# A change to a kernel

A Trainium2 kernel in raw Bass. Each change is traced through the code before it is run; then its result is given, and at the end why.

## The inputs

The reference program's inputs, by name, type and shape:

~~~text
x: float32 [16, 128, 256]
ctx_1024: float32 [16, 128, 256]
mask_BxS2_ff1: float32 [16, 128]
L0_xattn_Wq: float32 [256, 256]
L0_xattn_bq: float32 [256]
L0_xattn_Wk: float32 [256, 256]
L0_xattn_bk: float32 [256]
L0_xattn_Wv: float32 [256, 256]
L0_xattn_bv: float32 [256]
L0_xattn_Wo: float32 [256, 256]
L0_xattn_bo: float32 [256]
L0_ffn_Wr: float32 [256, 8]
L0_ffn_rb: float32 [8]
L0_ffn_W1: float32 [8, 256, 512]
L0_ffn_W2: float32 [8, 512, 256]
L0_ffn_W3: float32 [8, 256, 512]
L0_ffn_Ws1: float32 [256, 512]
L0_ffn_Ws2: float32 [512, 256]
L0_ffn_Ws3: float32 [256, 512]
L1_xattn_Wq: float32 [256, 256]
L1_xattn_bq: float32 [256]
L1_xattn_Wk: float32 [256, 256]
L1_xattn_bk: float32 [256]
L1_xattn_Wv: float32 [256, 256]
L1_xattn_bv: float32 [256]
L1_xattn_Wo: float32 [256, 256]
L1_xattn_bo: float32 [256]
L1_ffn_router_weight: float32 [16, 256]
L1_ffn_e_bias: float32 [16]
L1_ffn_gate_w: float32 [16, 128, 256]
L1_ffn_up_w: float32 [16, 128, 256]
L1_ffn_down_w: float32 [16, 256, 128]
L1_ffn_sh_gate_w: float32 [256, 256]
L1_ffn_sh_up_w: float32 [256, 256]
L1_ffn_sh_down_w: float32 [256, 256]
~~~

## The kernel

This version passes the check below. Parts that the changes do not touch are left out, as marked.

~~~python
from contextlib import ExitStack
import numpy as np
import concourse.bass as bass
from concourse import mybir
B, S, D = 16, 128, 256
HEADS, HD = 16, 16
P = 128
KT = D // P
BLK = 4
NBLK = B // BLK
TOK = B * S
N = BLK * S
GRP = 4
NG = HEADS // GRP
VW = 32
# ... lines 16 to 19 left out
LOGIT_SCALE = 1.0 / 16.0
ROUTE_SCALE = 2.5
TILE = 256
TILES = (TOK * TOP0 + E0 * (TILE - 1)) // TILE
XW = D + 2
SHARED = UNITS - 2
BIG = 3.3895313892515355e38
def program(nc, x, ctxT, maskrow, tab_in, ident_in, aw, ab, arow, rw, rrow, fw, sort_in, empty_in, sorted_x, summed, out):
# ... lines 28 to 30 left out
    AX = mybir.AxisListType
    ds = bass.ds
    ctx = ExitStack()
    with ctx:
        def sb(stack, name, shape, dt):
            return stack.enter_context(nc.sbuf_tensor(name, shape, dt))
        def sem(name):
            return ctx.enter_context(nc.semaphore(name))
# ... lines 39 to 44 left out
        ident = sb(ctx, "ident", [P, P], F32)
# ... lines 46 to 66 left out
        NE, TOPS = [E0, E1], [TOP0, TOP1]
# ... lines 68 to 71 left out
        logit = sb(ctx, "logit", [P, B, E1], F32)
# ... lines 73 to 95 left out
        pick = sb(at, "pick", [P, GRP, P], BF16)
# ... lines 97 to 117 left out
        xs = sb(ft, "xs", [P, 2, 2, XW], F32)
        xsT_hi = sb(ft, "xsT_hi", [P, 2, KT, TILE], F32R)
        xsT_lo = sb(ft, "xsT_lo", [P, 2, KT, TILE], F32R)
        act_sb = sb(ft, "act_sb", [P, 2, N], F32)
        hid = sb(ft, "hid", [P, 2, N], F32)
        xn_all = sb(ft, "xn_all", [P, B, XW], F32)
        hid_hi = sb(ft, "hid_hi", [P, 2, 2, N], F32R)
        hid_lo = sb(ft, "hid_lo", [P, 2, 2, N], F32R)
# ... lines 126 to 132 left out
        hit = sb(ft, "hit", [P, B, E0], F32)
# ... lines 134 to 139 left out
        place_w = sb(ft, "place_w", [P, 2, B], F32)
        tile_w = sb(ft, "tile_w", [P, TILES, 2], F32)
# ... lines 142 to 144 left out
        bank = [ctx.enter_context(nc.psum_tensor(f"bank{i}", [P, 512], F32)) for i in range(8)]
# ... lines 146 to 159 left out
        LN = {n: sem(n) for n in ("ln_stat", "ln_var", "ln_std", "ln_rstd", "ln_xn", "ln_T", "ln_hi", "ln_lo")}
# ... lines 161 to 167 left out
        RT = {n: sem(n) for n in ("rprod", "rT", "rturn", "rcopy", "rfun_in", "rfun")}
        TS = stage_sems(["const_in", "const", "pick", "rank", "idx", "scatter", "tlabel", "w_in0", "w_in1",
                         "w_in2", "w_in3", "w_hi", "w_lo",
                         "x_in0", "x_in1", "xT", "xhi", "xlo", "up", "act", "hid", "hhi", "hlo", "down", "ycopy",
                         "y_out0", "y_out1", "add"], "tile")
# ... lines 173 to 206 left out
        STEPS = 2 * NBLK
        def step_no(it, ls):
            return it * STEPS + ls
        def tile_no(it, ls, j, J):
            return it * (STEPS * J) + (ls * J + j)
        def unit_bank(l, m, item):
            if l == 0 and m == 0:
                return {K0: 4, K1: 5, Q0: 6, Q1: 7, V0: 2, V1: 3}[item]
# ... lines 215 to 222 stand in the diff
            def load_x(n):
                sp.dma_start(xres[:, BLK * n:BLK * (n + 1), :],
                             x[BLK * n:BLK * (n + 1)].rearrange("b s d -> s b d")).then_inc(s_x[n], 16)
            sp.dma_start(ctx_raw[:], ctxT[:, :, 0:N]).then_inc(AT[0]["ctx_in"], 16)
            sp.dma_start(aw_raw[:, 0, :], aw[0][:, W_FROM[0][W_ORDER[0][0]], :]).then_inc(AT[0]["aw_in0"], 16)
            load_x(0)
            sp.dma_start(ident[:], ident_in).then_inc(s_ident, 16)
# ... lines 230 to 246 left out
            for l in range(2):
# ... lines 248 to 284 left out
                if l == 0:
# ... lines 286 to 289 left out
                    def tile_x(it, q):
                        j = it * 2 + q
                        if isinstance(it, int) and it == 0:
# ... lines 293 to 298 stand in the diff
                    sp.wait_ge(TS["scatter"], 16 * 2 * B)
                    tile_x(0, 0)
                    tile_x(0, 1)
                    sp.wait_ge(f["acc"], STEPS * BLK)
# ... lines 303 to 308 left out
                    continue
# ... lines 310 to 320 left out
        def _(pool):
            def add_bias(m, n, bo, a):
                pool.wait_ge(LN["ln_xn"], 4 * (NBLK * m + n) + 4)
                rows = xres[:, BLK * n:BLK * (n + 1), :]
                nc.gpsimd.tensor_tensor(rows, rows, bo[:].unsqueeze(1).to_broadcast([P, BLK, D]),
                                        ALU.add).then_inc(a["xbo"], 1)
            def split_unit(f, it, par, W):
                pool.wait_ge(f[f"w_in{par}"], it * 16 + 16)
                raw = w_raw[:, par, 0:W]
                nc.gpsimd.tensor_tensor(w_hi[par][:, 0:W], raw, zero_col[:].to_broadcast([P, W]),
                                        ALU.subtract).then_inc(f["w_hi"], 1)
                pool.wait_ge(f["w_hi"], it * 2 + par + 1)
                nc.gpsimd.tensor_tensor(w_lo[par][:, 0:W], w_raw[:, par, 0:W],
                                        w_hi[par][:, 0:W].bitcast(F32), ALU.subtract).then_inc(f["w_lo"], 1)
            def context_low(a, m):
                pool.wait_ge(a["ctx_hi"], m + 1)
                nc.gpsimd.tensor_tensor(ctx_lo[:], ctx_raw[:], ctx_hi[:].bitcast(F32),
                                        ALU.subtract).then_inc(a["ctx_lo"], 1)
            def sorting():
# ... lines 340 to 346 stand in the diff
                    elif j > 1:
                        pool.wait_ge(TS["w_lo"], 2 * j + h - 3)
                    nc.gpsimd.indirect_dma_start(
                        out=w_raw4[2 * (j % 2) + h], out_offset=None, in_=fw[0].rearrange("u p c -> (u p) c"),
                        in_offset=bass.IndirectOffsetOnAxis(ap=w_idx[:, h, j:j + 1], axis=0),
                        bounds_check=2 * E0 * P - 1, oob_is_err=True).then_inc(TS[f"w_in{2 * (j % 2) + h}"], 16)
# ... lines 353 to 362 stand in the diff
                    for b in range(B):
                        nc.gpsimd.indirect_dma_start(
# ... lines 365 to 370 stand in the diff
                    nc.gpsimd.tensor_copy(tile_w[:, j, :], xs[:, j % 2, :, D + 1]).then_inc(TS["tlabel"], 1)
                    nc.gpsimd.tensor_copy(tile_to[:, j, :], number).then_inc(TS["tlabel"], 1)
                def tile_sum(j):
                    pool.wait_ge(TS["ycopy"], j + 1)
                    pool.wait_ge(TS["tlabel"], 3 + 2 * j + 2)
                    if j:
                        pool.wait_ge(TS[f"y_out{(j - 1) % 2}"], 32 * ((j - 1) // 2 + 1))
                    for c in range(2):
                        nc.gpsimd.indirect_dma_start(
                            out=summed, out_offset=bass.IndirectOffsetOnAxis(ap=tile_to[:, j, c:c + 1], axis=0),
                            in_=y_sb[:, j % 2, c, :], in_offset=None, bounds_check=TOK + TILE, oob_is_err=True,
                            compute_op=ALU.add).then_inc(TS[f"y_out{j % 2}"], 16)
# ... lines 383 to 399 left out
            for l in range(2):
# ... lines 401 to 411 left out
                def three_parts(b):
# ... lines 413 to 415 left out
                    parts = low_col[:, b % 2, :].rearrange("p (r c) -> p r c", r=NG)
# ... lines 417 to 469 left out
        def _(act):
# ... lines 471 to 476 left out
            def normal(m, n):
                act.wait_ge(LN["ln_rstd"], 2 * (NBLK * m + n) + 2)
                for t in range(BLK):
                    dst = xn_all[:, BLK * n + t, 0:D] if m % 2 else xn[:, n % 2, t, :]
                    nc.scalar.activation(dst, xres[:, BLK * n + t, :], ACT.Identity, bias=shift[:, n, t:t + 1],
                                         scale=rstd[:, n, t:t + 1]).then_inc(LN["ln_xn"], 1)
            def high(m, n, halves=range(KT)):
                for k in halves:
                    act.wait_ge(LN["ln_T"], 2 * (NBLK * m + n) + k + 1)
                    nc.scalar.activation(xT_hi[:, k, N * n:N * (n + 1)], bank[ln_bank(m, n, k)][:],
                                         ACT.Copy).then_inc(LN["ln_hi"], 1)
            def router_copy(l, n):
                rows = slice(0, 2 * NE[l])
# ... lines 490 to 496 stand in the diff
                if s == 2 and isinstance(it, int) and it == 0:
                    act.wait_ge(FF[0]["y"], STEPS * 2)
                elif not (isinstance(it, int) and it == 0):
                    act.wait_ge(TS["down"], it * 4 + s - 3)
                nc.scalar.activation(w_hi4[s][:], w_raw4[s], ACT.Copy).then_inc(TS["w_hi"], 1)
            def tile_rows_high(it, q):
                act.wait_ge(TS["xT"], it * 2 + (q + 1))
                if not (isinstance(it, int) and it == 0):
                    act.wait_ge(TS["up"], it * 4 + (2 * q - 2))
                nc.scalar.activation(xsT_hi[:, q].rearrange("p k t -> p (k t)"), bank[4][:], ACT.Copy).then_inc(TS["xhi"], 1)
            def tile_out(it, q):
                act.wait_ge(TS["down"], it * 4 + (2 * q + 2))
# ... lines 509 to 511 left out
                for c in range(2):
                    w = tile_w[:, j, c:c + 1] if isinstance(it, int) else tile_w[:, ds(j, 1), c]
                    last = nc.scalar.activation(y_sb[:, q, c, :], bank[5 + q][:, D * c:D * (c + 1)], ACT.Copy, scale=w)
                last.then_inc(TS["ycopy"], 1)
            def tile_step(it, s, ahead, more, first):
                act.wait_ge(TS["up"], it * 4 + (s + 1))
                nc.scalar.activation(act_sb[:, s % 2, :], bank[2 * (s % 2) + 1][:], ACT.Silu).then_inc(TS["act"], 1)
                if s % 2 == 0 and more:
                    tile_rows_high(it + s // 2, 1 - s // 2)
                act.wait_ge(TS["hid"], it * 4 + (s + 1))
                if not (first and s < 2):
                    act.wait_ge(TS["down"], it * 4 + (s - 1))
                nc.scalar.activation(hid_hi[:, s % 2, 0, :], hid[:, s % 2, :],
                                     ACT.Copy).then_inc(TS["hhi"], 1)
                if ahead:
                    if first and s == 0:
                        tile_weights_high(0, 2)
                    tile_weights_high(it + (s + 3) // 4, (s + 3) % 4)
                if s % 2 == 0 and not (first and s == 0):
                    if s == 0:
# ... lines 532 to 551 stand in the diff
                def weights_high(steps):
                    for i in steps:
                        act.wait_ge(a[f"aw_in{i % 2}"], 16 * (i // 2 + 1))
                        nc.scalar.activation(aw_hi[:, W_ORDER[l][i]].rearrange("p k d -> p (k d)"), aw_raw[:, i % 2, :],
                                             ACT.Copy).then_inc(a["aw_hi"], 1)
                def context_high(m):
# ... lines 558 to 560 left out
                    nc.scalar.activation(ctx_hi[:], ctx_raw[:], ACT.Copy).then_inc(a["ctx_hi"], 1)
                def unit_out(m, item):
                    u = unit_no(l, m, item)
                    if l == 0:
                        if item in (Q0, Q1):
                            act.wait_ge(a["rot"], 2 * m + (u % 2) + 1)
                            for h in range(2):
                                nc.scalar.activation(q_half[:, m % 2, u % 2, h, :], qk[:, u % 2, :], ACT.Copy,
                                                     scale=half_col[:, h:h + 1]).then_inc(a[f"q{u % 2}set"], 1)
# ... lines 570 to 577 left out
                    else:
                        for h in range(2):
                            nc.scalar.activation(q_half[:, m % 2, 1, h, :], src, ACT.Identity, bias=q_bias[:, h:h + 1],
                                                 scale=quarter_col[:, h:h + 1]).then_inc(a["q1set"], 1)
# ... lines 582 to 650 left out
                else:
# ... lines 652 to 661 left out
                    high(2, 0)
# ... lines 663 to 666 left out
                    high(2, 1)
# ... lines 668 to 670 left out
                high(2 * l + 1, 2)
                router_copy(l, 0)
# ... lines 673 to 697 stand in the diff
                    with act.Fori(0, PAIRS - 2) as pair:
                        for s in range(4):
# ... lines 700 to 703 left out
                    if left:
                        for s in range(2):
# ... lines 706 to 713 stand in the diff
        def _(dve):
            def statistics(m, n):
# ... lines 716 to 720 left out
            def scales(m, n):
# ... lines 722 to 724 left out
                nc.vector.scalar_tensor_tensor(out=shift[:, n, :], in0=meanvar[:, n, :, 0], scalar=-1.0,
                                               in1=rstd[:, n, :], op0=ALU.mult, op1=ALU.mult).then_inc(LN["ln_rstd"], 1)
            def low(m, n, halves=range(KT)):
                for k in halves:
                    dve.wait_ge(LN["ln_hi"], 2 * (NBLK * m + n) + k + 1)
                    cols = slice(N * n, N * (n + 1))
                    nc.vector.tensor_tensor(xT_lo[:, k, cols], bank[ln_bank(m, n, k)][:],
                                            xT_hi[:, k, cols].bitcast(F32), ALU.subtract).then_inc(LN["ln_lo"], 1)
            def route(l, f):
                E, K = NE[l], TOPS[l]
                W = E + 8 - K
                done = [0]
                def link(ins):
                    done[0] += 1
                    ins.then_inc(f["route"], 1)
                    dve.wait_ge(f["route"], done[0])
                V = nc.vector
                lg, a0, a1 = logit[:, :, 0:E], rt[0][:, :, 0:E], rt[1][:, :, 0:E]
                sc, tk = score[:, :, 0:E], taken[:, :, 0:E]
                prods = bank[7][:, 0:B * 2 * E].rearrange("p (b c e) -> p b c e", b=B, c=2)
# ... lines 745 to 752 left out
                else:
                    V.tensor_tensor(a1, prods[:, :, 1, :], lg, ALU.add).then_inc(RT["rfun_in"], 1)
# ... lines 755 to 778 left out
                    yield
# ... lines 780 to 785 left out
                if l == 1:
                    yield
# ... lines 788 to 791 left out
                link(V.tensor_tensor(a0, tk, sc, ALU.not_equal))
                total, inv = r1[0][:, :, 0:1], r1[1][:, :, 0:1]
# ... lines 794 to 799 stand in the diff
                    link(V.tensor_tensor(a1, a1, lg, ALU.add))
                    link(V.reduce_max(r1[2][:, :, 0:1], a1, AX.X))
# ... lines 802 to 811 stand in the diff
                link(V.tensor_tensor(a1, a1, a0, ALU.mult))
                link(V.tensor_reduce(total, a1, AX.X, ALU.add))
                if l == 1:
                    link(V.tensor_scalar(total, total, 1e-20, None, ALU.add))
                link(V.reciprocal(inv, total))
                link(V.tensor_tensor(a1, a1, inv.to_broadcast([P, B, E]), ALU.mult))
                if l == 0:
                    for r in range(2):
# ... lines 820 to 826 stand in the diff
            def sort_tokens(V, link, picked):
                E = E0
                step, ahead = sort_c[:, P:P + E], sort_c[:, P + E:P + E + E * E].rearrange("p (e f) -> p e f", e=E)
                ranks, total = rank_sb[:, 0:B * E].rearrange("p (b e) -> p b e", e=E), rank_sb[:, B * E:(B + 1) * E]
                count, base, end = ntile[:, 0], ntile[:, 1], ntile[:, 2]
                link(V.tensor_tensor(cmp_e[:], total.unsqueeze(2).to_broadcast([P, E, E]),
                                     step.unsqueeze(1).to_broadcast([P, E, E]), ALU.is_gt))
                link(V.tensor_reduce(count, cmp_e[:], AX.X, ALU.add))
                link(V.tensor_tensor(cmp_e[:], count.unsqueeze(1).to_broadcast([P, E, E]), ahead, ALU.mult))
                link(V.tensor_reduce(base, cmp_e[:], AX.X, ALU.add))
                link(V.tensor_tensor(end, base, count, ALU.add))
                link(V.scalar_tensor_tensor(out=pos[:], in0=base.unsqueeze(1).to_broadcast([P, B, E]),
                                            scalar=float(TILE), in1=ranks, op0=ALU.mult, op1=ALU.add))
                link(V.scalar_tensor_tensor(out=pos1[:], in0=pos[:], scalar=1.0, in1=picked, op0=ALU.add, op1=ALU.mult))
                link(V.reduce_max(pair_pos[:, 0], pos1[:], AX.X))
# ... lines 842 to 844 left out
            def tiles_experts(V, link):
                E, end = E0, ntile[:, 2]
                tile_c = sort_c[:, P + E + E * E:P + E + E * E + TILES]
                lane = sort_c[:, P + E + E * E + TILES:P + E + E * E + TILES + 1]
                link(V.tensor_tensor(cmp_t[:], end.unsqueeze(1).to_broadcast([P, TILES, E]),
                                     tile_c.unsqueeze(2).to_broadcast([P, TILES, E]), ALU.is_le))
                link(V.tensor_reduce(of_tile[:], cmp_t[:], AX.X, ALU.add))
                link(V.tensor_scalar(of_tile[:], of_tile[:], float(E - 1), float(2 * P), ALU.min, ALU.mult))
                link(V.tensor_scalar(w_row[:, 0], of_tile[:], lane, None, ALU.add))
                link(V.tensor_scalar(w_row[:, 1], w_row[:, 0], float(P), None, ALU.add))
# ... lines 855 to 863 left out
            def tile_step(it, s, ahead, more):
# ... lines 865 to 870 left out
                nc.vector.tensor_tensor(hid_lo[:, s % 2, 0, :], hid[:, s % 2, :],
                                        hid_hi[:, s % 2, 0, :].bitcast(F32),
                                        ALU.subtract).then_inc(TS["hlo"], 1)
                if ahead:
                    tile_weights_low(it + s // 2, (s + 2) % 4)
            def tiles_back(n):
                dve.wait_ge(s_x[n], 32)
                rows = xres[:, BLK * n:BLK * (n + 1), :]
                nc.vector.tensor_tensor(rows, xn_all[:, BLK * n:BLK * (n + 1), 0:D], rows, ALU.add).then_inc(TS["add"], 1)
                dve.wait_ge(TS["add"], n + 1)
            def acc(f, it, ls, subs, first):
                par, n = divmod(ls, NBLK)
                for sub in subs:
                    dve.wait_ge(f["y"], step_no(it, ls) * 2 + (sub // 2 + 1))
                    if not (first and ls < NBLK):
                        dve.wait_ge(f["acc"], (step_no(it, ls) - NBLK) * 4 + (sub + 1))
                    rows = xres[:, BLK * n + sub, :]
                    nc.vector.scalar_tensor_tensor(
                        out=rows, in0=bank[4 + 2 * (ls % 2) + sub // 2][:, D * (sub % 2):D * (sub % 2 + 1)],
# ... lines 890 to 913 stand in the diff
                nc.vector.tensor_scalar(mask_b[:], mask_f[:], 1.0, -BIG, ALU.not_equal, ALU.mult).then_inc(s_vset, 1)
                nc.vector.tensor_scalar(mask_col[:], mask_col[:], 1.0, -BIG, ALU.not_equal, ALU.mult).then_inc(s_vset, 1)
                nc.vector.tensor_scalar(q_bias[:], quarter_col[:], bias_col[1][:, 3:4], None, ALU.mult).then_inc(s_vset, 1)
            def picks():
                dve.wait_ge(s_ident, 16)
                nc.vector.tensor_reduce(half_col[:], ident[:].rearrange("p (r j d) -> p j r d", r=NG, j=2), AX.XY,
                                        ALU.add).then_inc(s_cols, 1)
                strips = ident[:].rearrange("p (r c) -> p r c", r=NG)
                nc.vector.tensor_reduce(pick_col[:], strips[:, :, 0:3 * GRP].rearrange("p r (k h) -> p h r k", k=3), AX.XY,
                                        ALU.add).then_inc(s_cols, 1)
                nc.vector.tensor_reduce(first_col[:], strips[:, :, 0], AX.X, ALU.add).then_inc(s_cols, 1)
                dve.wait_ge(s_cols, 3)
                nc.vector.tensor_scalar(quarter_col[:], half_col[:], 0.25, None, ALU.mult).then_inc(s_cols, 1)
                nc.vector.tensor_copy(first_row[:], first_col[:].to_broadcast([P, P])).then_inc(s_cols, 1)
                dve.wait_ge(s_cols, 5)
            def pick_rows():
                nc.vector.tensor_copy(ident_bf[:], ident[:]).then_inc(s_picks, 1)
                nc.vector.tensor_copy(pick[:], pick_col[:].unsqueeze(2).to_broadcast([P, GRP, P])).then_inc(s_picks, 1)
            for l in range(2):
# ... lines 933 to 1063 left out
                else:
# ... lines 1065 to 1076 left out
                    low(2, 0)
# ... lines 1078 to 1085 left out
                    low(2, 1)
                    scales(2, 2)
                    scales(2, 3)
                attend()
# ... lines 1090 to 1106 stand in the diff
                    tile_rows_low(0, 0)
                    for s in range(4):
                        tile_step(0, s, True, True)
# ... lines 1110 to 1113 left out
                    for s in range(4):
                        tile_step(PAIRS - 1, s, s < 2 or left, s == 0 or left)
                    if left:
# ... lines 1117 to 1123 stand in the diff
                    acc(f, HALF - 1, ls, range(BLK), False)
        @block.tensor
        def _(pe):
            def rows_turned(m, n, k):
                pe.wait_ge(LN["ln_xn"], 4 * (NBLK * m + n) + 4)
                for t in range(BLK):
                    src = xn_all[:, BLK * n + t, 0:D] if m % 2 else xn[:, n % 2, t, :]
                    last = nc.tensor.transpose(bank[ln_bank(m, n, k)][:, P * t:P * (t + 1)],
                                               src[:, P * k:P * (k + 1)], ident[:])
                last.then_inc(LN["ln_T"], 1)
            def products(dst, left, right, finish=True):
                pairs = [(lh, rh) for k in range(KT)
                         for lh, rh in ((left[0](k), right[0](k)), (left[1](k), right[0](k)),
                                        (left[0](k), right[1](k)))]
# ... lines 1138 to 1148 stand in the diff
                    for c in range(2):
                        def w(part):
                            return lambda k: part[par][:, (c * KT + k) * P * J + P * j:(c * KT + k) * P * J + P * (j + 1)]
                        cols = slice(N * n, N * (n + 1))
                        last = products(bank[2 * r + c][:], (w(w_hi), w(w_lo)),
                                        (lambda k: xT_hi[:, k, cols], lambda k: xT_lo[:, k, cols]))
                    last.then_inc(f["up"], 1)
            def down(f, J, it, ls, first):
                par = ls // NBLK
                pe.wait_ge(f["hlo"], tile_no(it, ls, J, J))
                if not (first and ls < 2):
                    pe.wait_ge(f["acc"], (step_no(it, ls) - 1) * 4)
                for sub in range(BLK):
                    rows = slice(P * sub, P * (sub + 1))
                    pairs = []
                    for j in range(J):
                        cols = slice(4 * P * J + D * j, 4 * P * J + D * (j + 1))
                        hh, hl = hid_hi[:, ls % 2, j, rows], hid_lo[:, ls % 2, j, rows]
                        wh, wl = w_hi[par][:, cols], w_lo[par][:, cols]
                        pairs += [(hh, wh), (hl, wh), (hh, wl)]
                    dst = bank[4 + 2 * (ls % 2) + sub // 2][:, D * (sub % 2):D * (sub % 2 + 1)]
                    for i, (h, w) in enumerate(pairs):
                        last = nc.tensor.matmul(dst, h, w, start=(i == 0), stop=(i == len(pairs) - 1))
                    if sub % 2:
                        last.then_inc(f["y"], 1)
            def ranks():
                pe.wait_ge(TS["const"], 2)
                pe.wait_ge(TS["pick"], 2)
                dst = bank[7][:, 256:256 + (B + 1) * E0]
                nc.tensor.matmul(dst, before_bf[:], pick_bf[:].rearrange("p b e -> p (b e)"), start=True, stop=False)
                for b in range(B):
                    last = nc.tensor.matmul(dst.rearrange("p (b e) -> p b e", e=E0)[:, b + 1:B + 1, :], ones_bf[:],
                                            pick_bf[:, b, :].unsqueeze(1).to_broadcast([P, B - b, E0]),
                                            start=False, stop=(b == B - 1))
# ... lines 1183 to 1189 stand in the diff
                    for c in range(2):
                        last = nc.tensor.transpose(bank[4][:, TILE * k + P * c:TILE * k + P * (c + 1)],
                                                   xs[:, q, c, P * k:P * (k + 1)], ident[:])
                last.then_inc(TS["xT"], 1)
            def tile_up(it, s, first):
# ... lines 1195 to 1198 left out
                if not (first and s < 2):
                    pe.wait_ge(TS["hid"], it * 4 + (s - 1))
                for c in range(2):
                    for j in range(2):
                        def w(part):
                            return lambda k: part[s][:, (c * KT + k) * 2 * P + P * j:(c * KT + k) * 2 * P + P * (j + 1)]
                        last = products(bank[2 * (s % 2) + c][:, TILE * j:TILE * (j + 1)], (w(w_hi4), w(w_lo4)),
                                        (lambda k: xsT_hi[:, q, k, :], lambda k: xsT_lo[:, q, k, :]))
                last.then_inc(TS["up"], 1)
            def tile_down(it, s, first):
                q, h = divmod(s, 2)
                pe.wait_ge(TS["hlo"], it * 4 + (s + 1))
# ... lines 1211 to 1213 left out
                for c in range(2):
                    for j in range(2):
                        hh, hl = (p[:, s % 2, 0, TILE * j + P * c:TILE * j + P * (c + 1)] for p in (hid_hi, hid_lo))
                        wh, wl = (p[s][:, 4 * 2 * P + D * j:4 * 2 * P + D * (j + 1)] for p in (w_hi4, w_lo4))
                        todo += [(c, hh, wh), (c, hl, wh), (c, hh, wl)]
                for i, (c, left, right) in enumerate(todo):
                    last = nc.tensor.matmul(bank[5 + q][:, D * c:D * (c + 1)], left, right,
                                            start=(h == 0 and i == 0), stop=(h == 1 and i == len(todo) - 1))
                last.then_inc(TS["down"], 1)
            def tile_step(it, s, turn, ahead, first):
                if s % 2 == 0 and turn:
                    tile_turn(it + s // 2, 1 - s // 2)
# ... lines 1226 to 1237 stand in the diff
                def unit(m, item):
                    u = unit_no(l, m, item)
# ... lines 1240 to 1245 left out
                    else:
                        pe.wait_ge(LN["ln_lo"], 2 * (NBLK * 2 * l + m + 1))
                        cols = slice(N * m, N * (m + 1))
                        right = (lambda k: xT_hi[:, k, cols], lambda k: xT_lo[:, k, cols])
                    products(bank[unit_bank(l, m, item)][:], (wt(aw_hi), wt(aw_lo)), right).then_inc(a["proj"], 1)
                def values(m, item):
                    pe.wait_ge(a["ctx_lo"], m + 1)
                    h = (V0, V1).index(item)
                    for c in range(2):
                        rows = slice(P * (2 * h + c), P * (2 * h + c + 1))
                        last = products(bank[unit_bank(l, m, item)][:, D * c:D * (c + 1)],
# ... lines 1257 to 1266 left out
                def scores(b):
# ... lines 1268 to 1277 left out
                    for u in range(KT):
                        for h in range(2):
                            for r in range(NG):
                                rows = slice(32 * r, 32 * r + 32)
                                at_col = 256 * u + S * h
                                last = nc.tensor.matmul(bank[r][:, at_col:at_col + S], q_half[rows, n % 2, u, h, cols],
                                                        k_full[rows, n % 2, u, cols], start=(u == 0 and h == 0),
                                                        stop=(l == 0 and u == KT - 1 and h == 1))
                    if l == 1:
                        for r in range(NG):
                            rows = slice(32 * r, 32 * r + 32)
                            last = nc.tensor.matmul(bank[r][:].rearrange("p (h t) -> p h t", h=GRP), first_row[rows, :],
# ... lines 1290 to 1292 left out
                def scores_turned(b):
# ... lines 1294 to 1303 left out
                    for u in range(KT):
                        for r in range(NG):
                            rows = slice(32 * r, 32 * r + 32)
# ... lines 1307 to 1309 left out
                    for h in range(GRP):
                        for r in range(NG):
                            rows = slice(32 * r, 32 * r + 32)
# ... lines 1313 to 1348 left out
                def turned_back(b):
                    pe.wait_ge(a["ocopy"], b + 1)
                    for g in range(NG):
                        last = nc.tensor.transpose(bank[0][:, S * g:S * (g + 1)], o_turned[:, b % 2, S * g:S * (g + 1)],
                                                   ident[:])
                    last.then_inc(a["oback"], 1)
                def output_turned(b):
# ... lines 1356 to 1359 left out
                    for k in range(KT):
                        src = o_sb[:, b % 2, 8 * k:8 * (k + 1), :].rearrange("p h d -> p (h d)")
                        last = nc.tensor.transpose(bank[7][:, P * k:P * (k + 1)], src, ident[:])
                    last.then_inc(a["oT"], 1)
                def projected(b):
# ... lines 1365 to 1373 left out
                    for k in range(KT):
                        last = nc.tensor.matmul(bank[6][:, 0:D], oT[:, b % 2, k, :], aw_out[:, k, :],
                                                start=(k == 0), stop=(k == KT - 1))
                    last.then_inc(a["wo"], 1)
                def attend():
# ... lines 1379 to 1411 left out
                    router_products(0)
                    for k in range(KT):
                        rows_turned(2 * l + 1, 2, k)
                    router_products(1)
                E = NE[l]
                def router_products(n):
                    pe.wait_ge(LN["ln_lo"], 2 * (NBLK * (2 * l + 1) + n + 1))
                    if n == NBLK - 1:
                        pe.wait_ge(RT["rT"], NBLK * l + n)
                    pairs = [(p[:, k, N * n:N * (n + 1)], k) for k in range(KT) for p in (xT_hi, xT_lo)]
                    for i, (p, k) in enumerate(pairs):
# ... lines 1423 to 1435 stand in the diff
                    pe.wait_ge(s_ident, 16)
                    for k in range(KT):
                        rows_turned(0, 0, k)
# ... lines 1439 to 1458 left out
                else:
# ... lines 1460 to 1475 left out
                    for k in range(KT):
                        banks_read(0, (X0, X1)[k])
                        rows_turned(2, 1, k)
# ... lines 1479 to 1485 left out
                    lows_turned(0)
                    banks_read(1, X0)
# ... lines 1488 to 1506 stand in the diff
                    for s in range(4):
                        tile_step(0, s, True, True, True)
# ... lines 1509 to 1513 left out
                        tile_step(PAIRS - 1, s, s == 0 or left, s < 3 or left, False)
                    if left:
# ... lines 1516 to 1523 stand in the diff
def kernel(**inputs):
    import concourse.bacc as bacc
# ... lines 1526 to 1555 left out
    rows = [np.arange(E0) * TILE, (np.arange(E0)[None, :] < np.arange(E0)[:, None]).reshape(-1), np.arange(TILES)]
# ... lines 1557 to 1572 left out
    parts = []
# ... lines 1574 to 1589 left out
~~~

## The check

Each version is built for the chip and then run in the instruction-level simulator with its race detector on. The run must end, and the outputs must be finite and agree with the reference within bounds. A version can fail by a data race, a semaphore race, a deadlock, NaN or inf, wrong values, a read of memory that it has not written, or a refusal by the build. The simulator fills memory that was never written with NaN and refuses most reads of bytes that still belong to an earlier tile.

## Change 1, to the kernel above

~~~diff
--- before.py
+++ after.py
@@ -215,8 +215,10 @@
             if l == 1 and (m == 0 or m == 1 and item in (K0, K1, V0)):
                 return {K0: 0, K1: 1, V0: 2, V1: 3, Q0: 4, Q1: 5}[item]
             return slot_bank(l, m, item)
+        def router_rows(l, n):
+            return xs[0:2 * NE[l], n % 2].rearrange("p c d -> p (c d)")[:, 0:N]
         def router_bank(n):
-            return (0, 1, 4, 4)[n]
+            return (0, 1, 4, 6)[n]
         block = ctx.enter_context(nc.Block())
         @block.sync
         def _(sp):
@@ -293,6 +295,7 @@
                             pass
                         else:
                             sp.wait_ge(TS["xT"], j - 1)
+                            sp.wait_ge(TS["tlabel"], it * 4 + (2 * q + 1))
                         rows = sorted_x[ds(j * TILE, TILE), :] if not isinstance(it, int) else \
                             sorted_x[j * TILE:(j + 1) * TILE, :]
                         sp.dma_start(xs[:, q], rows.rearrange("(c p) d -> p c d", p=P)).then_inc(TS[f"x_in{q}"], 16)
@@ -340,7 +343,6 @@
                 pool.wait_ge(TS["const_in"], 16 * 5)
                 nc.gpsimd.tensor_copy(before_bf[:], sort_c[:, 0:P]).then_inc(TS["const"], 1)
                 nc.gpsimd.memset(ones_bf[:], 1.0).then_inc(TS["const"], 1)
-                pool.wait_ge(TS["idx"], 1)
                 def tile_weights(j, h):
                     if j == 1:
                         pool.wait_ge(FF[0]["w_lo"], 2)
@@ -353,10 +355,10 @@
                 pool.wait_ge(LN["ln_xn"], 2 * B)
                 nc.gpsimd.tensor_copy(xn_all[:, :, D], sort_c[:, NSORT:NSORT + B]).then_inc(TS["tlabel"], 1)
                 for r in range(2):
+                    pool.wait_ge(TS["idx"], r + 1)
                     if r:
-                        for j in range(2):
-                            for h in range(2):
-                                tile_weights(j, h)
+                        for h in range(2):
+                            tile_weights(0, h)
                         pool.wait_ge(TS["scatter"], 16 * B)
                     nc.gpsimd.tensor_copy(xn_all[:, :, D + 1], place_w[:, r, :]).then_inc(TS["tlabel"], 1)
                     pool.wait_ge(TS["tlabel"], r + 2)
@@ -365,6 +367,8 @@
                             out=sorted_x, out_offset=bass.IndirectOffsetOnAxis(ap=place[:, r, b:b + 1], axis=0),
                             in_=xn_all[:, b, :], in_offset=None,
                             bounds_check=TILES * TILE - 1, oob_is_err=True).then_inc(TS["scatter"], 16)
+                for h in range(2):
+                    tile_weights(1, h)
                 def tile_labels(j):
                     number = xs[:, j % 2, :, D]
                     pool.wait_ge(TS[f"x_in{j % 2}"], 16 * (j // 2 + 1))
@@ -490,7 +494,7 @@
                 act.wait_ge(RT["rprod"], NBLK * l + n + 1)
                 if n >= 2:
                     act.wait_ge(RT["rturn"], NBLK * l + n - 1)
-                nc.scalar.activation(act_sb[rows, n % 2, :], bank[router_bank(n)][rows, :],
+                nc.scalar.activation(router_rows(l, n), bank[router_bank(n)][rows, :],
                                      ACT.Copy).then_inc(RT["rT"], 1)
             def tile_weights_high(it, s):
                 act.wait_ge(TS[f"w_in{s}"], it * 16 + 16)
@@ -532,20 +536,23 @@
                         tile_out(it - 1, 1)
                     else:
                         tile_out(it, 0)
-            def experts(f, J, it, first, between=None):
-                for ls in range(STEPS):
+            def silu(f, J, it, ls, j):
+                r = (ls * J + j) % 2
+                act.wait_ge(f["up"], tile_no(it, ls, j, J) + 1)
+                nc.scalar.activation(act_sb[:, r, :], bank[2 * r + 1][:], ACT.Silu).then_inc(f["act"], 1)
+            def hidden_high(f, J, it, ls, j, first):
+                act.wait_ge(f["hid"], tile_no(it, ls, j, J) + 1)
+                if not (first and ls < 2):
+                    act.wait_ge(f["y"], (step_no(it, ls) - 1) * 2)
+                nc.scalar.activation(hid_hi[:, ls % 2, j, :], hid[:, (ls * J + j) % 2, :],
+                                     ACT.Copy).then_inc(f["hhi"], 1)
+            def experts(f, J, it, first, between=None, begin=0):
+                for ls in range(begin, STEPS):
                     for j in range(J):
                         if between:
                             between(ls, j)
-                        t = tile_no(it, ls, j, J)
-                        act.wait_ge(f["up"], t + 1)
-                        nc.scalar.activation(act_sb[:, (ls * J + j) % 2, :], bank[2 * ((ls * J + j) % 2) + 1][:],
-                                             ACT.Silu).then_inc(f["act"], 1)
-                        act.wait_ge(f["hid"], t + 1)
-                        if not (first and ls < 2):
-                            act.wait_ge(f["y"], (step_no(it, ls) - 1) * 2)
-                        nc.scalar.activation(hid_hi[:, ls % 2, j, :], hid[:, (ls * J + j) % 2, :],
-                                             ACT.Copy).then_inc(f["hhi"], 1)
+                        silu(f, J, it, ls, j)
+                        hidden_high(f, J, it, ls, j, first)
             act.wait_ge(s_set, 2)
             for l in range(2):
                 a, f, J = AT[l], FF[l], JT[l]
@@ -673,25 +680,42 @@
                 router_copy(l, 1)
                 deviation(2 * l + 1, NBLK - 1)
                 normal(2 * l + 1, NBLK - 1)
-                router_copy(l, 2)
-                high(2 * l + 1, NBLK - 1)
-                router_copy(l, 3)
-                act.wait_ge(RT["rturn"], NBLK * (l + 1))
                 E = NE[l]
-                prods = bank[7][:, 0:B * 2 * E].rearrange("p (b c e) -> p b c e", b=B, c=2)
-                nc.scalar.activation(logit[:, :, 0:E], prods[:, :, 0, :], ACT.Copy,
-                                     scale=LOGIT_SCALE if l == 0 else 1.0).then_inc(RT["rcopy"], 1)
+                def logits():
+                    act.wait_ge(RT["rturn"], NBLK * (l + 1))
+                    prods = bank[7][:, 0:B * 2 * E].rearrange("p (b c e) -> p b c e", b=B, c=2)
+                    nc.scalar.activation(logit[:, :, 0:E], prods[:, :, 0, :], ACT.Copy,
+                                         scale=LOGIT_SCALE if l == 0 else 1.0).then_inc(RT["rcopy"], 1)
                 def router_function():
                     act.wait_ge(RT["rfun_in"], l + 1)
                     nc.scalar.activation(rt[1][:, :, 0:E], rt[1][:, :, 0:E],
                                          ACT.Exp if l == 0 else ACT.Sigmoid).then_inc(RT["rfun"], 1)
                 def between(ls, j):
-                    if l == 0 and ls == 0 and j == 1:
+                    if l == 1 and ls == 2:
+                        logits()
                         router_function()
-                    if ls >= STEPS - 2 and j == 0:
+                    if l == 0 and ls == 1 and j == 1:
+                        router_function()
+                    if l == 0 and ls >= STEPS - 2 and j == 0:
                         tile_weights_high(0, ls - (STEPS - 2))
+                silu(f, J, 0, 0, 0)
                 if l == 0:
-                    experts(f, J, 0, True, between)
+                    silu(f, J, 0, 0, 1)
+                    high(1, NBLK - 1)
+                    hidden_high(f, J, 0, 0, 0, True)
+                    router_copy(0, 2)
+                    hidden_high(f, J, 0, 0, 1, True)
+                    router_copy(0, 3)
+                    logits()
+                else:
+                    router_copy(1, 2)
+                    hidden_high(f, J, 0, 0, 0, True)
+                    high(3, NBLK - 1)
+                    silu(f, J, 0, 1, 0)
+                    router_copy(1, 3)
+                    hidden_high(f, J, 0, 1, 0, True)
+                if l == 0:
+                    experts(f, J, 0, True, between, 1)
                     tile_rows_high(0, 0)
                     for s in range(4):
                         tile_step(0, s, True, True, True)
@@ -706,8 +730,7 @@
                             tile_step(PAIRS, s, False, False, False)
                     tile_out(*divmod(TILES - 1, 2))
                     continue
-                router_function()
-                experts(f, J, 0, True)
+                experts(f, J, 0, True, between, 2)
                 with act.Fori(1, HALF) as it:
                     experts(f, J, it, False)
         @block.vector
@@ -794,6 +817,7 @@
                 if l == 0:
                     V.memset(pick_bf[:, B, :], 0.0).then_inc(TS["pick"], 1)
                     V.tensor_copy(pick_bf[:, 0:B, :], a0).then_inc(TS["pick"], 1)
+                    yield
                     dve.wait_ge(TS["rank"], 1)
                     V.tensor_copy(rank_sb[:], bank[7][:, 256:256 + (B + 1) * E]).then_inc(TS["pick"], 1)
                     link(V.tensor_scalar(a1, a0, -1.0, 1e30, ALU.add, ALU.mult))
@@ -802,10 +826,7 @@
                     V.tensor_tensor(a1, a1, r1[2][:, :, 0:1].to_broadcast([P, B, E]),
                                     ALU.subtract).then_inc(RT["rfun_in"], 1)
                     dve.wait_ge(TS["pick"], 3)
-                    yield
                     sort_tokens(V, link, a0)
-                    tiles_experts(V, link)
-                    yield
                     dve.wait_ge(RT["rfun"], l + 1)
                 else:
                     yield
@@ -820,7 +841,13 @@
                         link(V.tensor_tensor(hit[:], pos1[:], pair_pos[:, r].unsqueeze(2).to_broadcast([P, B, E]),
                                              ALU.is_equal))
                         link(V.tensor_tensor(hit[:], hit[:], a1, ALU.mult))
-                        link(V.tensor_reduce(place_w[:, r], hit[:], AX.X, ALU.add))
+                        if r == 0:
+                            V.tensor_reduce(place_w[:, r], hit[:], AX.X, ALU.add).then_inc(TS["idx"], 1)
+                            dve.wait_ge(TS["idx"], 1)
+                            yield
+                        else:
+                            link(V.tensor_reduce(place_w[:, r], hit[:], AX.X, ALU.add))
+                    tiles_experts(V, link)
                     V.tensor_copy(w_idx[:], w_row[:]).then_inc(TS["idx"], 1)
                 else:
                     link(V.tensor_scalar(gate[:, 2:E + 2, :], a1.rearrange("p b e -> p e b"), ROUTE_SCALE, None, ALU.mult))
@@ -890,24 +917,26 @@
                         scalar=gate[:, ds(it * 2 + par, 1), BLK * n + sub] if not isinstance(it, int)
                         else gate[:, it * 2 + par, BLK * n + sub:BLK * n + sub + 1],
                         in1=rows, op0=ALU.mult, op1=ALU.add).then_inc(f["acc"], 1)
-            def experts(f, J, it, first, between=None):
-                for ls in range(STEPS):
+            def hidden(f, J, it, ls, j):
+                r = (ls * J + j) % 2
+                dve.wait_ge(f["act"], tile_no(it, ls, j, J) + 1)
+                nc.vector.tensor_tensor(hid[:, r, :], bank[2 * r][:], act_sb[:, r, :], ALU.mult).then_inc(f["hid"], 1)
+            def hidden_low(f, J, it, ls, j):
+                dve.wait_ge(f["hhi"], tile_no(it, ls, j, J) + 1)
+                nc.vector.tensor_tensor(hid_lo[:, ls % 2, j, :], hid[:, (ls * J + j) % 2, :],
+                                        hid_hi[:, ls % 2, j, :].bitcast(F32), ALU.subtract).then_inc(f["hlo"], 1)
+            def experts(f, J, it, first, between=None, begin=0):
+                for ls in range(begin, STEPS):
                     for j in range(J):
                         if between:
                             between(ls, j)
-                        t, r = tile_no(it, ls, j, J), (ls * J + j) % 2
-                        dve.wait_ge(f["act"], t + 1)
-                        nc.vector.tensor_tensor(hid[:, r, :], bank[2 * r][:], act_sb[:, r, :],
-                                                ALU.mult).then_inc(f["hid"], 1)
+                        hidden(f, J, it, ls, j)
                         subs = range(2 * j, 2 * j + 2) if J == 2 else range(BLK)
                         if ls >= 2:
                             acc(f, it, ls - 2, subs, first)
                         elif not first:
                             acc(f, it - 1, ls - 2 + STEPS, subs, False)
-                        dve.wait_ge(f["hhi"], t + 1)
-                        nc.vector.tensor_tensor(hid_lo[:, ls % 2, j, :], hid[:, r, :],
-                                                hid_hi[:, ls % 2, j, :].bitcast(F32),
-                                                ALU.subtract).then_inc(f["hlo"], 1)
+                        hidden_low(f, J, it, ls, j)
             def first_constants():
                 dve.wait_ge(s_in, 16 * 9)
                 dve.wait_ge(s_mask, 16)
@@ -1090,17 +1119,31 @@
                 next_statistics(NBLK - 1)
                 low(2 * l + 1, 2)
                 scales(2 * l + 1, NBLK - 1)
-                low(2 * l + 1, NBLK - 1)
-                dve.wait_ge(RT["rturn"], NBLK * (l + 1))
                 parts = route(l, f)
-                next(parts)
                 def between(ls, j):
-                    if ls or j:
-                        next(parts, None)
+                    next(parts, None)
                     if l == 0 and ls >= STEPS - 2 and j == 0:
                         tile_weights_low(0, ls - (STEPS - 2))
+                hidden(f, J, 0, 0, 0)
                 if l == 0:
-                    experts(f, J, 0, True, between)
+                    hidden(f, J, 0, 0, 1)
+                    low(1, NBLK - 1)
+                    hidden_low(f, J, 0, 0, 0)
+                    hidden_low(f, J, 0, 0, 1)
+                    next(parts)
+                    hidden(f, J, 0, 1, 0)
+                    next(parts)
+                    hidden_low(f, J, 0, 1, 0)
+                    hidden(f, J, 0, 1, 1)
+                    hidden_low(f, J, 0, 1, 1)
+                else:
+                    hidden_low(f, J, 0, 0, 0)
+                    low(3, NBLK - 1)
+                    hidden(f, J, 0, 1, 0)
+                    hidden_low(f, J, 0, 1, 0)
+                    next(parts)
+                if l == 0:
+                    experts(f, J, 0, True, between, 2)
                     for ls in range(STEPS - 2, STEPS):
                         acc(f, 0, ls, range(BLK), False)
                     dve.wait_ge(f["acc"], STEPS * BLK)
@@ -1117,7 +1160,7 @@
                         for s in range(2):
                             tile_step(PAIRS, s, False, False)
                     continue
-                experts(f, J, 0, True, between)
+                experts(f, J, 0, True, between, 2)
                 with dve.Fori(1, HALF) as it:
                     experts(f, J, it, False)
                 for ls in range(STEPS - 2, STEPS):
@@ -1138,11 +1181,11 @@
                 for i, (lh, rh) in enumerate(pairs):
                     last = nc.tensor.matmul(dst, lh, rh, start=(i == 0), stop=(i == len(pairs) - 1))
                 return last
-            def up(l, f, J, it, ls, first):
+            def up(l, f, J, it, ls, first, js=None):
                 par, n = divmod(ls, NBLK)
                 if n == 0:
                     pe.wait_ge(f["w_lo"], it * 2 + (par + 1))
-                for j in range(J):
+                for j in js or range(J):
                     r = (ls * J + j) % 2
                     if not (first and ls * J + j < 2):
                         pe.wait_ge(f["hid"], tile_no(it, ls, j, J) - 1)
@@ -1183,7 +1226,6 @@
                 last.then_inc(TS["rank"], 1)
             def tile_turn(it, q):
                 pe.wait_ge(TS[f"x_in{q}"], it * 16 + 16)
-                pe.wait_ge(TS["tlabel"], it * 4 + (3 + 2 * q + 2))
                 if not (isinstance(it, int) and it == 0 and q == 0):
                     pe.wait_ge(TS["xlo"], it * 2 + q)
                 for k in range(KT):
@@ -1226,12 +1268,24 @@
                 if ahead:
                     tile_up(it + (s + 1) // 4, (s + 1) % 4, first and s < 3)
                 tile_down(it, s, first)
-            def experts(l, f, J, it, first, final):
+            def router_turn(l, n):
+                E = NE[l]
+                pe.wait_ge(RT["rT"], NBLK * l + n + 1)
+                for t in range(BLK):
+                    at_col = 2 * E * (BLK * n + t)
+                    last = nc.tensor.transpose(bank[7][:, at_col:at_col + 2 * E],
+                                               router_rows(l, n)[:, P * t:P * (t + 1)], ident[0:2 * E, 0:2 * E])
+                last.then_inc(RT["rturn"], 1)
+            def experts(l, f, J, it, first, final, bank_read=None):
                 for ls in range(STEPS):
+                    if first and ls == 0:
+                        continue
                     if ls + 1 < STEPS:
                         up(l, f, J, it, ls + 1, first)
                     elif not final:
                         up(l, f, J, it + 1, 0, False)
+                    if first and ls == 1:
+                        bank_read()
                     down(f, J, it, ls, first)
             for l in range(2):
                 a, f, J = AT[l], FF[l], JT[l]
@@ -1423,13 +1477,6 @@
                         last = nc.tensor.matmul(bank[router_bank(n)][0:2 * E, :], route_wr[l][:, k].rearrange("p c e -> p (c e)"),
                                                 p, start=(i == 0), stop=(i == len(pairs) - 1))
                     last.then_inc(RT["rprod"], 1)
-                def router_turn(n):
-                    pe.wait_ge(RT["rT"], NBLK * l + n + 1)
-                    for t in range(BLK):
-                        at_col = 2 * E * (BLK * n + t)
-                        last = nc.tensor.transpose(bank[7][:, at_col:at_col + 2 * E],
-                                                   act_sb[0:2 * E, n % 2, P * t:P * (t + 1)], ident[0:2 * E, 0:2 * E])
-                    last.then_inc(RT["rturn"], 1)
                 if l == 0:
                     pe.wait_ge(a["aw_lo"], 1)
                     unit(0, K0)
@@ -1488,19 +1535,36 @@
                     banks_read(1, X1)
                 attend()
                 pe.wait_ge(a["xadd"], B)
-                router_turn(0)
-                router_turn(1)
+                router_turn(l, 0)
+                router_turn(l, 1)
                 up(l, f, J, 0, 0, True)
-                router_products(2)
-                for k in range(KT):
-                    rows_turned(2 * l + 1, NBLK - 1, k)
-                router_turn(2)
-                router_products(3)
-                router_turn(3)
                 if l == 0:
+                    for k in range(KT):
+                        rows_turned(1, NBLK - 1, k)
+                    router_products(2)
+                    router_products(3)
+                    router_turn(0, 2)
+                    router_turn(0, 3)
+                    down(f, J, 0, 0, True)
+                    up(l, f, J, 0, 1, True, [0])
                     ranks()
-                    pe.wait_ge(TS["pick"], 3)
-                    experts(l, f, J, 0, True, True)
+                    up(l, f, J, 0, 1, True, [1])
+                else:
+                    router_products(2)
+                    for k in range(KT):
+                        rows_turned(3, NBLK - 1, k)
+                    up(l, f, J, 0, 1, True)
+                    router_turn(1, 2)
+                    router_products(3)
+                    down(f, J, 0, 0, True)
+                    router_turn(1, 3)
+                def last_bank_read():
+                    if l == 0:
+                        pe.wait_ge(TS["pick"], 3)
+                    else:
+                        pe.wait_ge(RT["rfun_in"], 2)
+                if l == 0:
+                    experts(l, f, J, 0, True, True, last_bank_read)
                     pe.wait_ge(f["acc"], STEPS * BLK)
                     tile_turn(0, 0)
                     tile_up(0, 0, True)
@@ -1516,8 +1580,7 @@
                         tile_step(PAIRS, 0, False, True, False)
                         tile_step(PAIRS, 1, False, False, False)
                     continue
-                pe.wait_ge(RT["rfun"], 2)
-                experts(l, f, J, 0, True, False)
+                experts(l, f, J, 0, True, False, last_bank_read)
                 with pe.Fori(1, HALF - 1) as it:
                     experts(l, f, J, it, False, False)
                 experts(l, f, J, HALF - 1, False, True)
~~~

### Trace

1. Hunks in order.
 - `router_rows` stages router rows in `xs`; `router_bank` gives n=3 bank 6 instead of 4.
 - SP `tile_x` gains a `tlabel` wait.
 - Pool: `idx` wait per r; `tile_weights(0,h)` at r=1, `tile_weights(1,h)` after the scatters.
 - ACT: `silu`, `hidden_high`, `begin`; router copies, `logits` and `router_function` move.
 - DVE: a yield before `rank`; `idx` becomes 1 at `place_w[:,0]`, 2 at `w_idx`; `hidden`, `hidden_low`, `begin`.
 - PE: `up(js)`; `tile_turn` loses its `tlabel` wait; `router_turn` moves; prologue reordered; `last_bank_read`.

2. Is the `xs` view legal? XW=258, so one q slot holds 2*258=516 floats, contiguous, and 512 are used. Slot n%2 is reused by copy n=2, which waits `rturn` >= 4l+1, and n=3, which waits 4l+2. The first `tile_x` waits `TS["scatter"], 16 * 2 * B`, which follows `idx`, the route, `rcopy` and `rturn` 4. The reuse is ordered. Whether `xs` shares bytes with an attention buffer rests on allocation lines left out.

3. l=0 prologue, J=2. PE: `up` writes banks 0,1 then 2,3 (up=2); `rows_turned(1,3)` waits ln_xn 32, which ACT gives before its silus; `router_products(2)` waits ln_lo 14; `router_products(3)` waits ln_lo 16 and rT 3.
 ACT: silu, silu, `high(1,3)`, hidden_high (hid 1), copy 2 (rprod 3), hidden_high (hid 2), copy 3 (rprod 4), logits (rturn 4).
 DVE: hidden, hidden, low(1,3), two hidden_low, then the route. Each wait has an earlier producer, so no cycle here.

4. Does bank 6 collide? Any read of a layer-norm bank for n=3 ends by ln_lo 16, which precedes `router_products(3)`. Copy 3 ends by rT 4, awaited by `router_turn(0,3)`, before down(1) writes banks 6,7. Copy 2 of bank 4 is covered by rT 3 before down(0) writes banks 4,5. No conflict.

5. Bank 7 at l=0: `ranks` waits pick 2, after DVE consumed `logit` from ACT. DVE copies ranks and raises pick to 3; `last_bank_read` waits 3 before down(1). For l=1, ACT reads bank 7, `rcopy` leads to the DVE read, `rfun_in` 2, then down(1). The DVE wait on `rcopy` sits in left-out lines, but `lg` needs it in any case.

6. Does the l=0 generator deadlock? On the printed yields, next 1 stops before `rank`. PE runs up(1,[0]) after hid>=1, then ranks. DVE runs hidden(1,0) after ACT silu 3, then next 2: rank, rfun_in, sort, wait `rfun`. ACT reaches `router_function` at (1,1) after hidden_high(1,0), which needs hid 3, already given. Next 2 continues to idx 1 and yields; next 3, at ls=2, gives idx 2. This holds provided the yield at the end of lines 755–778 is not on the l=0 path, which the print does not show.

7. l=1, J=1: ACT silu(0), copy 2, hidden_high(0), high(3,3), silu(1), copy 3, hidden_high(1); DVE hidden, hidden_low, low(3,3), hidden(1), hidden_low(1), next. PE `router_products(3)` needs ln_lo 32 and rT 7, both available; down(0) needs hlo 1. ACT logits at ls=2 needs rturn 8, which PE gives after down(0). The printed three yields need four nexts, and seven are offered. `up(0,1)` writes banks 2,3 just after `rows_turned(3,3)`; the body of `ln_bank` is left out.

8. Pool: idx 1 follows the `place_w[:,0]` reduce and, by DVE order and links, the positions. r=1 waits idx 2, after the linked `place_w[:,1]` and `w_idx`. `place_w[:,0]` is copied into `xn_all` column D+1, which is overwritten only after scatter 256. The counts agree: tlabel is 3 before the first tile.

9. Now the moved `tlabel` wait. Does the SP wait protect `xs`? Loading tile j needs labels(j-2), meaning tlabel 3+2(j-2)+2=2j+1=4it+2q+1, the new value. The overwrite is safe.

10. Did the removed wait order anything else? `tile_labels(j)` on Pool writes `tile_w[:, j, :]`; ACT `tile_out(j)` reads it as `scale=w`. Before, PE `tile_turn(j)` waited 4it+3+2q+2=2j+5, labels(j) complete, and the chain xT, up, down carried that to ACT for every tile.
 Now a middle trip: `tile_out(it,0)` at s=2 follows `tile_rows_high(it+1,0)`, which waits xT of tile j+2; that turn waits x_in of j+2, whose load waited tlabel 2j+5. So labels(j) are still ordered. The odd tile at s=0 of the next pair follows the same path through `tile_rows_high(it,1)`.

11. The last trip: for tiles TILES-2 and TILES-1 there is no tile j+2, so no load, no SP wait and no turn. `tile_out(*divmod(TILES - 1, 2))` prints only `act.wait_ge(TS["down"], ...)`. The down chain goes back to x_in of the same tile, and Pool's label copy only shares that x_in as its own starting point.
 Could a `y_out` wait close it? It would cover the scatter of tile j-2; `tile_sum(j-2)` waits only tlabel 3+2(j-2)+2, labels(j-2). Even if labels(j) were issued earlier on Pool, the Trainium skill's GPSIMD page says completion gates what waits on the instruction's semaphore and does not hold back the next Pool instruction, so queue order is not completion.

12. Lines 509–511 might hold a direct `tlabel` wait. They must define `j`, and they need the reuse guard for `y_sb`; in this file's style a guard takes an `if` and a wait, which fills the three lines. The print cannot settle it. If no such wait is there, the read of `tile_w` for the last two tiles is unordered with Pool's write.

13. Weighing: the prologue's semaphores and banks close on the printed lines, and the sort split closes. The remaining exposure is the RAW on `tile_w` in the final tiles, whose only printed ordering was the deleted PE wait. Timing would usually give right values, so the race detector would be the first to object. The forecast is a data race, with real doubt because of the left-out lines of `tile_out`.

Verdict before the run: it fails with a data race (chance of passing: 45 in 100).

### Result

The version failed with a data race.

~~~text
RaceCondition: Single-core race (core 0)
READ(tile_w) without proper synchronization with prior op WRITE(tile_w) which is Pool instruction #266, but this READ is only synchronized with Pool instructions through #261.
Prior Instruction I-924 :  PL TensorCopy wait:S[x_in1_tile]>=176 out=[dt.float32@tile_w_set+42:[[46, 128], [1, 2]]] in=[dt.float32@xs_set+773:[[1032, 128], [258, 2]]]  update:S[tlabel_tile]++1
Current Instruction I-1859 : ACT Activation wait:S[y_out1_tile]>=320 out=[dt.float32@y_sb_set+512:[[1024, 128], [1, 256]]] in=[dt.float32@bank6_set:[[512, 128], [1, 256]], 0, dt.float32@tile_w_set+42:[[46, 128], [1, 1]], 0] func=ActivationFunctionType.Copy 
~~~

## Trying a fix

Step 11 found this. Element 42 of tile_w and x_in1_tile at 176 both give j=21, which is TILES-2; Pool writes that label and the ACT read takes it from bank6. tile_out needs its own tlabel wait, 3+2*j+2, which leaves tile_turn free of labels.

~~~diff
--- before.py
+++ after.py
@@ -511,4 +511,5 @@
             def tile_out(it, q):
                 act.wait_ge(TS["down"], it * 4 + (2 * q + 2))
+                act.wait_ge(TS["tlabel"], it * 4 + (2 * q + 5))
                 if not (isinstance(it, int) and it == 0):
                     act.wait_ge(TS[f"y_out{q}"], it * 32)
~~~

With j = 2*it+q, the count 4*it+2*q+5 covers both label copies of tile j, so every scale read follows its write, the last two tiles included. tile_sum(j) already needs that count before it can use ycopy, so no cycle should arise; later tlabel increments follow the counted ones on Pool. The remaining risk is another unordered access in the reordered prologue or in left-out lines that the first race hid. Chance of passing: 86 in 100.

The patched version passed the check.

The run confirms that ACT's own wait closes the race; it was not run on a chip. The patch cures the fault and keeps PE's turn free of labels. Its count also includes the `tile_to` copy, which ACT does not read; `4 * it + 2 * q + 4` would cover `tile_w`. The forecast has `tile_sum` need tlabel "before it can use ycopy", but it waits for `TS["ycopy"]` first. The text before the patch says that the ACT read takes the label from bank6; by the message, bank6 is the activation's data input, and the label is its scale operand, read from `tile_w`. Restoring PE's wait is another place.

## Why change 1 failed

The rule comes from the message and the code: a semaphore wait must order ACT's read of `tile_w` after Pool's write. Before the change, PE's `pe.wait_ge(TS["tlabel"], it * 4 + (3 + 2 * q + 2))` did so through xT, up and down.

The Trainium skill's architecture page calls unsynchronised access to the same memory a real hazard. Whether a chip is harmed here is not run.

The trace in hindsight. Steps 10 and 11 decided it and hold: the load of tile j+2 carries the order in the middle trips, and the last two tiles have no such load. Step 11's account of the `y_out` wait holds too.

Step 12 rested on left-out lines; the result settles its doubt, since the detector found no order there. The yield doubt in step 6 and the unseen allocation and `ln_bank` in steps 2 and 7 were left open; the patched version keeps all that code, so the check found no fault there. The same race on tile 22 is likely but was not shown, since the message names only tile 21; the patched wait covers both.

To carry over. When a wait moves from a consumer chain to the reload of a later buffer slot, list every datum the old wait ordered and test the final trips, where no later reload exists to carry the order.
